# A change to a kernel

A Trainium2 kernel in Tile for eight cores. Each change is traced through the code before it is run; then its result is given, and at the end why.

## The inputs

From the reference program:

~~~python
kernel_name = 'mk_decoder_postln_d1_seqx_r2_33f22c'
~~~

The reference program's inputs, by name, type and shape, before any split over the cores:

~~~text
x: bfloat16 [8, 100, 512]
ctx_1024: bfloat16 [8, 722, 512]
L0_attn_key: bfloat16 [1024, 4, 512]
L0_attn_value: bfloat16 [1024, 4, 512]
L0_attn_u_w: bfloat16 [1024, 512]
L0_attn_u_b: bfloat16 [1024]
L0_attn_v_w: bfloat16 [1024, 512]
L0_attn_v_b: bfloat16 [1024]
L0_attn_o_w: bfloat16 [512, 1024]
L0_attn_o_b: bfloat16 [512]
L0_attn_pos: bfloat16 [8, 1023]
L0_attn_zero: bfloat16 [8, 1]
L0_attn_neg: bfloat16 [8, 1023]
L0_xattn_Wq: bfloat16 [512, 512]
L0_xattn_bq: bfloat16 [512]
L0_xattn_Wk: bfloat16 [512, 512]
L0_xattn_bk: bfloat16 [512]
L0_xattn_Wv: bfloat16 [512, 512]
L0_xattn_bv: bfloat16 [512]
L0_xattn_Wo: bfloat16 [512, 512]
L0_xattn_bo: bfloat16 [512]
L0_ffn_W1: bfloat16 [8, 2048, 512]
L0_ffn_W2: bfloat16 [8, 512, 2048]
L0_ffn_Wr: bfloat16 [8, 512]
~~~

## The kernel

This version passes the check below.

~~~python
from concourse import mybir
import concourse.bass as bass
C = ("core_a", "core_b", "hbm")
AF = mybir.ActivationFunctionType
OP = mybir.AluOpType
AX = mybir.AxisListType
ET = mybir.EngineType
BF = mybir.dt.bfloat16
F32 = mybir.dt.float32
GROUPS = [list(range(8))]
def input_shard_spec():
    return {
        "ctx_1024": (C, None, None),
        "L0_attn_u_w": (C, None),
        "L0_attn_u_b": (C,),
        "L0_attn_v_w": (C, None),
        "L0_attn_v_b": (C,),
        "L0_attn_o_w": (None, C),
        "L0_attn_pos": (C, None),
        "L0_attn_zero": (C, None),
        "L0_attn_neg": (C, None),
        "L0_xattn_Wq": (("core_a", "core_b"), "hbm"),
        "L0_xattn_Wk": (("core_a", "core_b"), "hbm"),
        "L0_xattn_Wv": (("core_a", "core_b"), "hbm"),
        "L0_ffn_W1": (C, None, None),
        "L0_ffn_W2": (C, None, None),
    }
def kernel(tc, ins, outs):
    nc = tc.nc
    out = outs[0]
    x = ins["x"]
    NB = 256
    EXPLN = "natural_log_exp_and_others"
    SILU = "silu_and_others"
    SYNC = mybir.DependencyInfo(mybir.DependencyClass.Sync, mybir.DependencyReason.DATA)
    with (
        tc.sbuf_pool(name="sb", bufs=1) as sb,
        tc.psum_pool(name="pa", bufs=5) as pa,
        tc.psum_pool(name="pt", bufs=3) as pt,
        tc.manual_schedule(engines={ET.PE, ET.Activation, ET.DVE}),
    ):
        V, S, G, T = nc.vector, nc.scalar, nc.gpsimd, nc.tensor
        def psA():
            return pa.tile([128, 512], F32, name="A", tag="A")
        def psF():
            return pt.tile([128, 512], F32, name="T", tag="T")
        def psT():
            return pt.tile([128, 1024], BF, name="T", tag="T")
        def mm(o, lhsT, rhs, start, stop, **kw):
            return T.matmul(o, lhsT=lhsT, rhs=rhs, start=start, stop=stop, skip_group_check=True, **kw)
        pid = nc.sync.partition_id()
        xt = sb.tile([128, 7, 512], BF, name="xt", tag="xt")
        def load_x(g0, g1):
            nc.sync.dma_start(out=xt[:, g0:g1, :], in_=x[:, 0:96, :].rearrange("n (b g) d -> b n g d", g=6)[:, :, g0:g1, :])
        uvw = sb.tile([128, 2, 512], BF, name="uvw")
        load_x(0, 2)
        nc.sync.dma_start(out=uvw[:, 0, :], in_=ins["L0_attn_u_w"][:, :])
        nc.sync.dma_start(out=uvw[:, 1, :], in_=ins["L0_attn_v_w"][:, :])
        load_x(2, 4)
        load_x(4, 6)
        nc.sync.dma_start(out=xt[0:32, 6, :], in_=x[:, 96:100, :].rearrange("n b d -> b n d"))
        wm = sb.tile([128, 3, 256], BF, name="wm")
        for i, k in enumerate("kvq"):
            nc.sync.dma_start(out=wm[:, i, :], in_=ins["L0_xattn_W" + k][:, :])
        ow = sb.tile([128, 4, 128], BF, name="ow")
        nc.sync.dma_start(out=ow[:], in_=ins["L0_attn_o_w"][:, :].rearrange("(t p) f -> p t f", p=128))
        ctx = sb.tile([100, 512], BF, name="ctx")
        nc.sync.dma_start(out=ctx[:], in_=ins["ctx_1024"][0, 0:100, :])
        xr = sb.tile([100, 512], BF, name="xr")
        nc.sync.dma_start(out=xr[:], in_=x[bass.ds(pid, 1), :, :].rearrange("o b d -> (o b) d"))
        rows = sb.tile([1, 5, 512], BF, name="rows")
        for i, k in enumerate(["L0_attn_o_b", "L0_xattn_bq", "L0_xattn_bk", "L0_xattn_bv", "L0_xattn_bo"]):
            nc.sync.dma_start(out=rows[0:1, i, :], in_=ins[k][:].unsqueeze(0))
        wr = sb.tile([8, 512], BF, name="wr")
        nc.sync.dma_start(out=wr[:], in_=ins["L0_ffn_Wr"][:, :])
        won = sb.tile([128, 4, 512], BF, name="won", tag="won")
        nc.sync.dma_start(out=won[:], in_=ins["L0_xattn_Wo"][:, :].rearrange("(t p) d -> p t d", p=128))
        w1 = sb.tile([128, 16, 512], BF, name="w1")
        w2 = sb.tile([128, 4, 2048], BF, name="w2")
        w1v = ins["L0_ffn_W1"][0].rearrange("(t p) d -> p t d", p=128)
        w2v = ins["L0_ffn_W2"][0].rearrange("(t p) f -> p t f", p=128)
        nc.sync.dma_start(out=w1[:, 0:4, :], in_=w1v[:, 0:4, :])
        idn = sb.tile([128, 128], BF, name="idn")
        G.memset(idn[:], 0.0)
        G.affine_select(out=idn[:], in_=idn[:], compare_op=OP.not_equal, fill=1.0, base=0,
                        pattern=[[-1, 128]], channel_multiplier=1)
        hk = sb.tile([64, 8, 8], BF, name="hk")
        G.memset(hk[:], 0.0)
        G.affine_select(out=hk[0:8], in_=hk[0:8], compare_op=OP.not_equal, fill=1.0, base=0,
                        pattern=[[1, 8], [-1, 8]], channel_multiplier=1)
        G.affine_select(out=hk[32:39], in_=hk[32:39], compare_op=OP.not_equal, fill=1.0, base=1,
                        pattern=[[-1, 8], [1, 8]], channel_multiplier=1)
        sel = sb.tile([64, 8, 16, 8], BF, name="sel")
        s8 = sb.tile([64, 8, 8], BF, name="s8")
        G.memset(s8[:], 0.0)
        G.affine_select(out=s8[:], in_=s8[:], compare_op=OP.not_equal, fill=1.0, base=0,
                        pattern=[[1, 8], [-1, 8]], channel_multiplier=0)
        tcol = sb.tile([64, 1], BF, name="tcol")
        V.memset(tcol[:], 0.0)
        G.dma_start(out=tcol[0:1, :], in_=ins["L0_attn_zero"][:, :])
        G.dma_start(out=tcol[1:8, :], in_=ins["L0_attn_pos"][0:1, 0:7].rearrange("o k -> k o"))
        G.dma_start(out=tcol[32:39, :], in_=ins["L0_attn_neg"][0:1, 0:7].rearrange("o k -> k o"))
        ubv = sb.tile([1, 256], BF, name="ubv")
        G.dma_start(out=ubv[:, 0:128], in_=ins["L0_attn_u_b"][:].unsqueeze(0))
        G.dma_start(out=ubv[:, 128:256], in_=ins["L0_attn_v_b"][:].unsqueeze(0))
        bm = sb.tile([128, 16, 8], BF, name="bm")
        G.memset(bm[:], 1.0)
        G.affine_select(out=bm[:], in_=bm[:], compare_op=OP.is_ge, fill=0.0, base=0,
                        pattern=[[-8, 16], [0, 8]], channel_multiplier=1)
        G.affine_select(out=bm[:], in_=bm[:], compare_op=OP.is_ge, fill=0.0, base=7,
                        pattern=[[8, 16], [0, 8]], channel_multiplier=-1)
        ones = sb.tile([128, 512], BF, name="ones")
        V.memset(ones[:], 1.0)
        eps = sb.tile([128, 2], F32, name="eps")
        V.memset(eps[:, 0:1], 1e-5)
        V.memset(eps[:, 1:2], 0.0)
        I100 = idn[0:100, 0:100]
        def warm(k, n=512):
            p = psA()
            for i in range(k):
                mm(p[:, 0:n], ones[:, 0:128], ones[:, 0:n], i == 0, i == k - 1)
        def bankA():
            return pa.tile([128, 1024], BF, name="A", tag="A")
        w1T = sb.tile([128, 64, 128], BF, name="w1T")
        w2T = sb.tile([128, 16, 512], BF, name="w2T")
        wtask = [0]
        def fill_pe(alloc=None, g=None):
            if g is None:
                g = wtask[0]
                wtask[0] += 1
            p = alloc() if alloc else psT()
            for i in range(8):
                f, k = 2 * (g % 8) + i // 4, i % 4
                src = w1[:, f, k * 128:(k + 1) * 128] if g < 8 else w2[:, k, f * 128:(f + 1) * 128]
                T.transpose(p[:, i * 128:(i + 1) * 128], src, idn[:])
            return g, p
        def fill_out(gp, eng):
            g, p = gp
            if g < 8:
                d = w1T[:, 8 * g:8 * g + 8, :].rearrange("p a b -> p (a b)")
            else:
                d = w2T[:, 2 * g - 16:2 * g - 14, :].rearrange("p a b -> p (a b)")
            if eng is S:
                S.copy(d, p[:])
            else:
                V.tensor_copy(d, p[:])
        def fill(eng, alloc=None):
            fill_out(fill_pe(alloc), eng)
        S.preload_act_table_set(EXPLN)
        warm(5)
        ss = sb.tile([128, 7], F32, name="ss")
        V.memset(ss[:], 1.0)
        rms = sb.tile([128, 7], F32, name="rms")
        rr = sb.tile([128, 7], F32, name="rr")
        rb = sb.tile([128, 7], BF, name="rb")
        xT = sb.tile([128, 7, 4, 128], BF, name="xT", tag="xT")
        uvT = sb.tile([128, 4, 2, 128], BF, name="uvT", tag="uvT")
        wmT = sb.tile([128, 768], BF, name="wmT")
        MT = [128] * 6 + [32]
        def sumsq(g, eng):
            m = MT[g]
            sq = sb.tile([128, 512], BF, name=f"sq{g % 4}")
            if eng is S:
                S.activation(out=sq[0:m], in_=xt[0:m, g, :], func=AF.Square, accum_out=ss[0:m, g:g + 1])
            else:
                V.scalar_tensor_tensor(out=sq[0:m], in0=xt[0:m, g, :], scalar=1.0, in1=xt[0:m, g, :],
                                       op0=OP.mult, op1=OP.mult, accum_out=ss[0:m, g:g + 1])
        def xtr(a):
            p = psT()
            n = 0
            for g in range(a, min(a + 2, 7)):
                m = MT[g]
                for k in range(4):
                    T.transpose(p[:, n:n + m], xt[0:m, g, k * 128:(k + 1) * 128], idn[0:m, 0:m])
                    n += m
            if a < 6:
                V.tensor_copy(xT[:, a:a + 2, :, :].rearrange("p a b c -> p (a b c)"), p[:])
            else:
                V.tensor_copy(xT[:, 6, :, 0:32], p[:, 0:128].rearrange("p (a b) -> p a b", a=4))
        puv = []
        def uv(g):
            m = MT[g]
            if g % 2 == 0:
                puv.append(psA())
            c = (g % 2) * 256
            for k in range(4):
                mm(puv[-1][0:m, c:c + 256], xT[:, g, k, 0:m], uvT[:, k, :, :], k == 0 and g % 2 == 0, False)
        V.tensor_copy(sel[:], s8[:].unsqueeze(2).to_broadcast([64, 8, 16, 8]))
        sumsq(0, S)
        xtr(0)
        p = psT()
        for w in range(2):
            for k in range(4):
                T.transpose(p[:, k * 256 + w * 128:k * 256 + w * 128 + 128], uvw[:, w, k * 128:(k + 1) * 128], idn[:])
        sumsq(1, S)
        V.tensor_copy(uvT[:].rearrange("p a b c -> p (a b c)"), p[:])
        sumsq(2, S)
        xtr(2)
        sumsq(3, S)
        sumsq(4, S)
        sumsq(6, S)
        sumsq(5, S)
        uv(0)
        xtr(4)
        uv(1)
        xtr(6)
        pw = psT()
        for a in range(3):
            for k in range(2):
                T.transpose(pw[:, (a * 2 + k) * 128:(a * 2 + k + 1) * 128], wm[:, a, k * 128:(k + 1) * 128], idn[:])
        uv(2)
        S.activation(out=rms[:], in_=ss[:], func=AF.Ln, bias=eps[:, 1:2], scale=1.0 / 512)
        S.activation(out=rms[:], in_=rms[:], func=AF.Exp, scale=0.5)
        S.preload_act_table_set(SILU)
        hkt = sb.tile([64, 8, 8], BF, name="hkt")
        tcf = sb.tile([64, 1], F32, name="tcf")
        V.tensor_copy(tcf[:], tcol[:])
        V.tensor_scalar(out=hkt[:], in0=hk[:], scalar1=tcf[:], scalar2=None, op0=OP.mult)
        V.tensor_scalar(out=rb[:], in0=rms[:], scalar1=1e-8, scalar2=None, op0=OP.add)
        V.tensor_scalar(out=rms[:], in0=rms[:], scalar1=1e-8, scalar2=None, op0=OP.add)
        V.reciprocal(out=rr[:], in_=rms[:])
        prb = psT()
        for g in range(7):
            T.transpose(prb[0:1, g * 128:g * 128 + MT[g]], rb[0:MT[g], g:g + 1], idn[0:MT[g], 0:MT[g]])
        rbT = sb.tile([1, 800], BF, name="rbT")
        V.tensor_copy(rbT[:, 0:512], prb[0:1, 0:512])
        V.tensor_copy(rbT[:, 512:800], prb[0:1, 512:800])
        uv(3)
        V.tensor_copy(wmT[:], pw[:, 0:768])
        def bias(g):
            m = MT[g]
            mm(puv[g // 2][0:m, (g % 2) * 256:(g % 2) * 256 + 256], rbT[0:1, g * 128:g * 128 + m], ubv[:], False, True)
        uvs = sb.tile([128, 7, 2, 128], BF, name="uvs")
        def silu(g):
            m = MT[g]
            S.activation(out=uvs[0:m, g, :, :], in_=puv[g // 2][0:m, (g % 2) * 256:(g % 2) * 256 + 256].rearrange("p (a b) -> p a b", a=2),
                         func=AF.Silu, scale=rr[0:m, g:g + 1])
        for g in range(4):
            bias(g)
            if g % 2:
                silu(g - 1)
                silu(g)
        p = psA()
        for n in range(8):
            mm(p[:, 0:8], sel[:, n, :, :].rearrange("p b n -> p (b n)"), hkt[:, n, :], n == 0, n == 7)
        TT = sb.tile([128, 128], BF, name="TT")
        V.tensor_tensor(out=TT[:].rearrange("p (b n) -> p b n", n=8), in0=p[:, 0:8].unsqueeze(1).to_broadcast([128, 16, 8]), in1=bm[:], op=OP.mult)
        wsum = sb.tile([8, 1], F32, name="wsum")
        V.tensor_reduce(out=wsum[:], in_=wr[:], axis=AX.X, op=OP.add)
        V.tensor_scalar(out=wsum[:], in0=wsum[:], scalar1=1.0 / 512, scalar2=None, op0=OP.mult)
        wc = sb.tile([8, 512], F32, name="wc")
        V.tensor_scalar(out=wc[:], in0=wr[:], scalar1=wsum[:], scalar2=None, op0=OP.subtract)
        wh = sb.tile([8, 2, 512], BF, name="wh")
        V.tensor_copy(wh[:, 0, :], wc[:])
        V.tensor_tensor(out=wh[:, 1, :], in0=wc[:], in1=wh[:, 0, :], op=OP.subtract)
        uv(4)
        uv(5)
        uv(6)
        for g in range(4, 7):
            bias(g)
            if g == 5:
                silu(4)
                silu(5)
        silu(6)
        def gather_w(h, stream):
            w = 512 if h == 0 else 256
            t = sb.tile([128, 8, w], BF, name=f"WT{h}", tag=f"WT{h}")
            with tc.collective(replica_groups=GROUPS, shared_outs=[t[:]], sems=1, stream=stream) as cc:
                inc = cc.remote_dma_broadcast_einops(t[:], wmT[:, 512 * h:512 * h + w], remote_sem=cc.sems[0], repeat="R p f -> S p R f")
                trig = cc.last_trigger
                cc.wait_inc(cc.sems[0], inc, acquire=[t[:]])
            return t, trig
        WT0, trig0 = gather_w(0, "wa")
        NEG = -1.0e30
        mask = sb.tile([100, 4, 100], BF, name="mask")
        G.memset(mask[:], 0.0)
        G.affine_select(out=mask[:], in_=mask[:], compare_op=OP.is_ge, fill=NEG, base=0,
                        pattern=[[0, 4], [-1, 100]], channel_multiplier=1)
        rm = sb.tile([128, 2, 100], BF, name="rm")
        G.memset(rm[:], 0.0)
        G.affine_select(out=rm[:], in_=rm[:], compare_op=OP.is_ge, fill=NEG, base=28,
                        pattern=[[0, 2], [1, 100]], channel_multiplier=-1)
        ce = sb.tile([128, 8, 100], BF, name="ce")
        G.memset(ce[:], 0.0)
        G.affine_select(out=ce[:], in_=ce[:], compare_op=OP.not_equal, fill=1.0, base=-28,
                        pattern=[[0, 8], [-1, 100]], channel_multiplier=1)
        G.affine_select(out=ce[0:32], in_=ce[0:32], compare_op=OP.not_equal, fill=1.0, base=0,
                        pattern=[[-1, 8], [0, 100]], channel_multiplier=1)
        um1 = sb.tile([100, 100], BF, name="um1")
        G.memset(um1[:], 0.0)
        G.affine_select(out=um1[:], in_=um1[:], compare_op=OP.is_gt, fill=-1.0, base=0,
                        pattern=[[1, 100]], channel_multiplier=-1)
        iota1 = sb.tile([100, NB], BF, name="iota1")
        G.iota(iota1[:], pattern=[[1, NB]], base=1, channel_multiplier=0, allow_small_or_imprecise_dtypes=True)
        nm = sb.tile([100, 2, 8], BF, name="nm")
        va = sb.tile([100, 16, 33], BF, name="va")
        G.memset(va[:, :, 32:33], 1.0)
        idn2 = sb.tile([100, 100], BF, name="idn2")
        G.tensor_scalar(out=idn2[:], in0=idn[0:100, 0:100], scalar1=2.0, scalar2=None, op0=OP.mult)
        zT = sb.tile([128, 8, 100], BF, name="zT", tag="zT")
        zv = zT[:, :, 0:96].rearrange("p n (b g) -> p g b n", g=6)
        for h in range(2):
            p = psA()
            pu = psT()
            for g in range(4 * h, min(4 * h + 4, 7)):
                m = MT[g]
                c = (g % 4) * 128
                mm(p[:, c:c + m], uvs[0:m, g, 1, :], TT[0:m, 0:m], g % 4 == 0, g in (3, 6))
                T.transpose(pu[:, c:c + m], uvs[0:m, g, 0, :], idn[0:m, 0:m])
            if h == 1:
                owT = sb.tile([128, 512], BF, name="owT")
                po = psT()
                for t in range(4):
                    T.transpose(po[:, t * 128:(t + 1) * 128], ow[:, t, :], idn[:])
                V.tensor_copy(owT[:], po[:, 0:512])
            ut = sb.tile([128, 512], BF, name=f"ut{h}", tag=f"ut{h}")
            if h == 0:
                V.tensor_copy(ut[:], pu[:, 0:512])
            else:
                S.copy(ut[:, 0:288], pu[:, 0:288])
                ctxT = sb.tile([128, 4, 100], BF, name="ctxT")
                pc = psT()
                for k in range(4):
                    T.transpose(pc[:, k * 100:(k + 1) * 100], ctx[:, k * 128:(k + 1) * 128], I100)
                S.copy(ctxT[:].rearrange("p a b -> p (a b)"), pc[:, 0:400])
            n = 4 if h == 0 else 2
            V.tensor_tensor(out=zv[:, 4 * h:4 * h + n, :, :], in0=p[:, 0:n * 128].rearrange("p (g b n) -> p g b n", g=n, n=8),
                            in1=ut[:, 0:n * 128].rearrange("p (g b n) -> p g b n", g=n, n=8), op=OP.mult)
            if h == 1:
                V.tensor_tensor(out=zT[:, :, 96:100].rearrange("p n b -> p b n"), in0=p[:, 256:288].rearrange("p (b n) -> p b n", n=8),
                                in1=ut[:, 256:288].rearrange("p (b n) -> p b n", n=8), op=OP.mult)
        p = psA()
        for i in range(3):
            for t in range(4):
                mm(p[:, i * 4 + t:i * 4 + t + 1], rows[0:1, (1, 2, 4)[i], t * 128:(t + 1) * 128], ones[0:1, 0:1], i == 0 and t == 0, False)
        cols = sb.tile([128, 12], F32, name="cols")
        V.tensor_copy(cols[:], p[:, 0:12])
        bocol = sb.tile([128, 4], BF, name="bocol")
        V.tensor_copy(bocol[:], p[:, 8:12])
        fill(V)
        part = sb.tile([100, 2, 8, 256], BF, name="part", tag="part")
        for h in range(2):
            for n in range(0, 8, 2):
                p = psA()
                for j in range(2):
                    mm(p[0:100, 256 * j:256 * j + 256], zT[:, n + j, :], owT[:, 256 * h:256 * h + 256], j == 0, j == 1)
                d = part[:, h, n:n + 2, :]
                i = p[0:100, :].rearrange("p (a b) -> p a b", a=2)
                if n % 4 == 0:
                    S.copy(d, i)
                else:
                    V.tensor_copy(d, i)
        S.preload_act_table_set(EXPLN)
        def exchange(src, dst, stream=None):
            with tc.collective(replica_groups=GROUPS, shared_outs=[d[:] for d in dst], sems=len(dst), stream=stream) as cc:
                for h in range(len(dst)):
                    inc = cc.remote_dma_broadcast_einops(dst[h][:], src[h], remote_sem=cc.sems[h], rearrange="R p S f -> S p R f")
                trig = cc.last_trigger
                for h in range(len(dst)):
                    cc.wait_inc(cc.sems[h], inc, acquire=[dst[h][:]])
            return trig
        rec1 = [sb.tile([100, 8, 256], BF, name=f"rec1{h}", tag=f"rec1{h}") for h in range(2)]
        trig1 = exchange([part[:, h, :, :] for h in range(2)], rec1)
        WT1, trig2 = gather_w(1, "wb")
        WTv = [w[:].rearrange("p (t u) (a k c) -> p t u a k c", u=2, a=a, k=2) for a, w in ((2, WT0), (1, WT1))]
        def wT(w, k):
            return WTv[w // 2][:, :, k // 2, w % 2, k % 2, :]
        for i in range(1, 8):
            if i < 4:
                d = nc.sync.dma_start(out=w1[:, 4 * i:4 * i + 4, :], in_=w1v[:, 4 * i:4 * i + 4, :])
            else:
                j = i - 4
                d = nc.sync.dma_start(out=w2[:, :, 512 * j:512 * j + 512], in_=w2v[:, :, 512 * j:512 * j + 512])
            tc.add_manual_dep(d.ins, trig1.ins.name, SYNC, reason="after the exchange")
        lnc = [0]
        def layernorm(p, dst, mid=None, pre=None, w=256):
            i = lnc[0]
            lnc[0] += 1
            st = sb.tile([100, 2, 6], F32, name=f"st{i}")
            mv = sb.tile([100, 2], F32, name=f"mv{i}")
            sc = sb.tile([100, 2], F32, name=f"sc{i}")
            V.bn_stats(out=st[:, 0, :], in_=p[0][0:100, 0:w])
            V.bn_stats(out=st[:, 1, :], in_=p[1][0:100, 0:512 - w])
            V.bn_aggr(out=mv[:], in_=st[:])
            if pre:
                pre()
            S.activation(out=sc[:, 1:2], in_=mv[:, 1:2], func=AF.Ln, bias=eps[0:100, 0:1], scale=1.0)
            S.activation(out=sc[:, 0:1], in_=sc[:, 1:2], func=AF.Exp, scale=-0.5)
            V.scalar_tensor_tensor(out=sc[:, 1:2], in0=mv[:, 0:1], scalar=-1.0, in1=sc[:, 0:1], op0=OP.mult, op1=OP.mult)
            if mid:
                mid(sc[:, 0:1])
            for a, b, q in ((0, w, 0), (w, 512, 1)):
                if q == 0 and not mid:
                    V.tensor_scalar(out=dst[:, a:b], in0=p[q][0:100, 0:b - a], scalar1=mv[:, 0:1], scalar2=sc[:, 0:1], op0=OP.subtract, op1=OP.mult)
                else:
                    S.activation(out=dst[:, a:b], in_=p[q][0:100, 0:b - a], func=AF.Identity, bias=sc[:, 1:2], scale=sc[:, 0:1])
        def acc2(terms):
            ps = [psA(), psA()]
            return ps, lambda h, a, b: [mm(ps[h][0:100, 0:256], terms[i][0], terms[i][1][:, 256 * h:256 * h + 256] if len(terms[i]) == 2 else terms[i][1][h][:, terms[i][2], :], i == 0, i == len(terms) - 1) for i in range(a, b)]
        kT = sb.tile([128, 4, 100], BF, name="kT")
        p = psA()
        for t in range(4):
            for k in range(4):
                mm(p[:, t * 100:(t + 1) * 100], wT(0, k)[:, t, :], ctxT[:, k, :], t == 0 and k == 0, t == 3 and k == 3)
        V.tensor_tensor(out=kT[:], in0=p[:, 0:400].rearrange("p (a b) -> p a b", a=4),
                        in1=cols[:, 4:8].unsqueeze(2).to_broadcast([128, 4, 100]), op=OP.add)
        terms = [(ones[0:1, 0:100], rows[0:1, 0, :]), (idn2[:], xr[:])] + [(I100, rec1, r) for r in range(8)]
        px, add = acc2(terms)
        p = psA()
        add(0, 0, 1)
        add(1, 0, 1)
        mm(p[0:100, :], ones[0:1, 0:100], rows[0:1, 3, :], True, False)
        add(0, 1, 2)
        add(1, 1, 2)
        for k in range(4):
            mm(p[0:100, :], ctxT[:, k, :], wT(1, k), False, k == 3)
        S.copy(va[:, :, 0:32], p[0:100, :].rearrange("p (h d) -> p h d", h=16))
        woT = sb.tile([128, 4, 512], BF, name="woT")
        def wo_part(h, copy):
            p = psT()
            for k in range(2):
                for t in range(4):
                    T.transpose(p[:, k * 512 + t * 128:k * 512 + t * 128 + 128], won[:, t, (2 * h + k) * 128:(2 * h + k) * 128 + 128], idn[:])
            copy(woT[:, 2 * h:2 * h + 2, :].rearrange("p a b -> p (a b)"), p[:])
        add(0, 2, 10)
        add(1, 2, 10)
        DA = 384
        PC = ((0, DA), (DA, 512))
        ov = [sb.tile([100, 8, b - a], BF, name=f"ov{a}", tag=("part", "rec11")[h]) for h, (a, b) in enumerate(PC)]
        ovr = [sb.tile([100, 8, b - a], BF, name=f"ovr{a}", tag=("xt", "rec10")[h]) for h, (a, b) in enumerate(PC)]
        wcT = sb.tile([128, 4, 2, 8], BF, name="wcT")
        p = psT()
        for k in range(4):
            for h in range(2):
                T.transpose(p[:, (2 * k + h) * 8:(2 * k + h) * 8 + 8], wh[:, h, k * 128:(k + 1) * 128], idn[0:8, 0:8])
        pwc = p
        ps = []
        def s_mask():
            ps.append(psA())
            mm(ps[-1][0:100, 0:400], I100, mask[:].rearrange("p a b -> p (a b)"), True, False)
        for i in range(2):
            s_mask()
        for t in ov:
            G.memset(t[:].rearrange("p a b -> p (a b)").bitcast(F32), 0.0)
        fl = fill_pe()
        x1 = sb.tile([100, 512], BF, name="x1")
        layernorm(px, x1, pre=lambda: V.tensor_copy(wcT[:].rearrange("p a b c -> p (a b c)"), pwc[:, 0:64]))
        fill_out(fl, S)
        pM = psF()
        for i in range(4):
            for k in range(4):
                for h in range(2):
                    mm(pM[:, 8 * i:8 * i + 8], won[:, k, i * 128:(i + 1) * 128], wcT[:, k, h, :], i == k == h == 0, False)
        for k in range(4):
            for h in range(2):
                mm(pM[0:1, 32:40], bocol[:, k:k + 1], wcT[:, k, h, :], False, k == 3 and h == 1)
        mT = sb.tile([128, 4, 2, 8], BF, name="mT")
        bw = sb.tile([1, 2, 8], BF, name="bw")
        pm = pM[:, 0:32].rearrange("p (a b) -> p a b", a=4)
        V.tensor_copy(mT[:, :, 0, :], pm)
        V.tensor_copy(bw[:, 0, :], pM[0:1, 32:40])
        V.tensor_tensor(out=mT[:, :, 1, :], in0=pm, in1=mT[:, :, 0, :], op=OP.subtract)
        V.tensor_tensor(out=bw[:, 1, :], in0=pM[0:1, 32:40], in1=bw[:, 0, :], op=OP.subtract)
        def transpose4(src, dst):
            p = psT()
            for k in range(4):
                T.transpose(p[:, k * 100:(k + 1) * 100], src[:, k * 128:(k + 1) * 128], I100)
            V.tensor_copy(dst[:].rearrange("p a b -> p (a b)"), p[:, 0:400])
        x1T = sb.tile([128, 4, 100], BF, name="x1T")
        transpose4(x1, x1T)
        for i in range(2):
            s_mask()
        wo_part(0, S.copy)
        qT = sb.tile([128, 4, 100], BF, name="qT")
        p = [psA(), psF()]
        for k in range(4):
            for t in range(4):
                c = (t % 3) * 100
                mm(p[t // 3][:, c:c + 100], wT(2, k)[:, t, :], x1T[:, k, :], t % 3 == 0 and k == 0, t in (2, 3) and k == 3)
        V.tensor_tensor(out=qT[:, 0:3, :], in0=p[0][:, 0:300].rearrange("p (a b) -> p a b", a=3),
                        in1=cols[:, 0:3].unsqueeze(2).to_broadcast([128, 3, 100]), op=OP.add)
        S.activation(out=qT[:, 3, :], in_=p[1][:, 0:100], func=AF.Identity, bias=cols[:, 3:4], scale=1.0)
        fill(S)
        PT = sb.tile([100, 16, 100], BF, name="PT")
        pst = []
        def s_max(i):
            V.tensor_reduce(out=nm[:, i // 2, 4 * (i % 2):4 * (i % 2) + 4], in_=ps[i][0:100, 0:400].rearrange("p (a b) -> p a b", a=4),
                            axis=AX.X, op=OP.max, negate=True)
        def s_part(i, reduce=True):
            q = slice(32 * i, 32 * i + 32)
            for t in range(4):
                mm(ps[i][0:100, t * 100:(t + 1) * 100], qT[q, t, :], kT[q, t, :], False, t == 3, tile_position=(32 * i, 0))
            if reduce:
                s_max(i)
        def st_part(i):
            q = slice(32 * i, 32 * i + 32)
            p = psA()
            pst.append(p)
            for t in range(4):
                mm(p[0:100, t * 100:(t + 1) * 100], kT[q, t, :], qT[q, t, :], t == 0, False, tile_position=(32 * i, 0))
        def nm_part(h):
            p = psT()
            T.transpose(p[0:8, 0:100], nm[:, h, :], I100)
            V.tensor_copy(rm[0:8, h, :], p[0:8, 0:100])
        def exp_part(i):
            p = pst[i]
            for t in range(4):
                mm(p[0:100, t * 100:(t + 1) * 100], ce[:, 4 * (i % 2) + t, :], rm[:, i // 2, :], False, t == 3)
            S.activation(out=PT[:, 4 * i:4 * i + 4, :], in_=p[0:100, 0:400].rearrange("p (a b) -> p a b", a=4),
                         func=AF.Exp, scale=1.0 / 32 ** 0.5)
        at = sb.tile([100, 16, 32], BF, name="at")
        atv = at[:].rearrange("p (t i) d -> p i t d", i=4)
        rs = sb.tile([100, 16], F32, name="rs")
        def pv_part(g):
            p = psA()
            for e in range(8):
                i, t = (8 * g + e) // 4, e % 4
                mm(p[0:100, e * 33:(e + 1) * 33], PT[:, 8 * g + e, :], va[:, 4 * t + i, :], e == 0, e == 7)
            pv = p[0:100, 0:264].rearrange("p (i t d) -> p i t d", i=2, t=4)
            rsv = rs[:, 8 * g:8 * g + 8].rearrange("p (i t) -> p i t", i=2)
            V.reciprocal(out=rsv, in_=pv[:, :, :, 32])
            V.tensor_tensor(out=atv[:, 2 * g:2 * g + 2, :, :], in0=pv[:, :, :, 0:32],
                            in1=rsv.unsqueeze(3).to_broadcast([100, 2, 4, 32]), op=OP.mult)
        s_part(0)
        s_part(1)
        s_part(2)
        s_part(3, False)
        st_part(0)
        wo_part(1, S.copy)
        st_part(1)
        st_part(2)
        nm_part(0)
        warm(3, 256)
        exp_part(0)
        exp_part(1)
        st_part(3)
        s_max(3)
        nm_part(1)
        warm(1)
        plg = psF()
        px = [psA(), psA()]
        mm(plg[0:100, 0:8], ones[0:1, 0:100], bw[:, 0, :], True, False)
        mm(plg[0:100, 0:8], ones[0:1, 0:100], bw[:, 1, :], False, False)
        for h in range(2):
            mm(px[h][0:100, 0:256], ones[0:1, 0:100], rows[0:1, 4, 256 * h:256 * h + 256], True, False)
        warm(1)
        exp_part(2)
        exp_part(3)
        pv_part(0)
        for h in range(2):
            mm(px[h][0:100, 0:256], I100, x1[:, 256 * h:256 * h + 256], False, False)
        for h in range(2):
            for k in range(4):
                mm(plg[0:100, 0:8], x1T[:, k, :], wcT[:, k, h, :], False, False)
        pv_part(1)
        fill(S)
        atT = sb.tile([128, 4, 100], BF, name="atT")
        transpose4(at[:].rearrange("p h d -> p (h d)"), atT)
        fill(S)
        for h in range(2):
            for k in range(4):
                mm(px[h][0:100, 0:256], atT[:, k, :], woT[:, k, 256 * h:256 * h + 256], False, k == 3)
        for h in range(2):
            for k in range(4):
                mm(plg[0:100, 0:8], atT[:, k, :], mT[:, k, h, :], False, h == 1 and k == 3)
        lg = sb.tile([100, 8], F32, name="lg")
        mx = sb.tile([100, 8], F32, name="mx")
        ld = sb.tile([100, 8], F32, name="ld")
        tk = sb.tile([100, 8], F32, name="tk")
        ex = sb.tile([100, 8], F32, name="ex")
        def router_top():
            V.tensor_copy(lg[:], plg[0:100, 0:8])
            V.max(out=mx[:], in_=lg[:])
            V.tensor_scalar(out=ld[:], in0=lg[:], scalar1=mx[:, 0:1], scalar2=None, op0=OP.subtract)
            V.tensor_scalar(out=tk[:], in0=lg[:], scalar1=mx[:, 1:2], scalar2=None, op0=OP.is_ge)
        def router_exp(rstd):
            S.activation(out=ex[:], in_=ld[:], func=AF.Exp, scale=rstd)
        x2 = sb.tile([100, 512], BF, name="x2")
        layernorm(px, x2, mid=router_exp, pre=router_top)
        gu = sb.tile([100, 8], F32, name="gu")
        gs = sb.tile([100, 1], F32, name="gs")
        V.scalar_tensor_tensor(out=gu[:], in0=tk[:], scalar=1.0, in1=ex[:], op0=OP.mult, op1=OP.mult, accum_out=gs[:])
        V.reciprocal(out=gs[:], in_=gs[:])
        gt = sb.tile([100, 8], F32, name="gt")
        V.tensor_scalar(out=gt[:], in0=gu[:], scalar1=gs[:], scalar2=None, op0=OP.mult)
        ge = sb.tile([100, 8], F32, name="ge")
        with tc.collective(replica_groups=GROUPS, shared_outs=[ge[:]], sems=1, stream="g") as cc:
            inc = cc.remote_dma_broadcast_einops(ge[:].unsqueeze(2), gt[:].unsqueeze(2), remote_sem=cc.sems[0], rearrange="R p S f -> S p R f")
            cc.wait_inc(cc.sems[0], inc, acquire=[ge[:]])
        xg = sb.tile([100, 8, 512], BF, name="xg", tag="xg")
        with tc.collective(replica_groups=GROUPS, shared_outs=[xg[:]], sems=1) as cc:
            inc = cc.remote_dma_broadcast_einops(xg[:], x2[:], remote_sem=cc.sems[0], repeat="R p f -> S p R f")
            cc.wait_inc(cc.sems[0], inc, acquire=[xg[:]])
        fill(V)
        fill(S)
        fill(V, bankA)
        fill(S, bankA)
        fill(S)
        mkb = sb.tile([100, 2, 8], BF, name="mkb")
        V.tensor_scalar(out=mkb[:, 0, :], in0=ge[:], scalar1=0.0, scalar2=None, op0=OP.is_gt)
        V.tensor_tensor_scan(out=mkb[:, 1, :], data0=ones[0:100, 0:8], data1=mkb[:, 0, :], initial=0.0, op0=OP.mult, op1=OP.add)
        p = psA()
        mm(p[0:100, 0:8], um1[:], mkb[:, 0, :], True, False)
        mm(p[0:100, 0:8], ones[0:100, 0:100], mkb[:, 1, :], False, False)
        mm(p[0:1, 8:9], mkb[:, 1, 7:8], ones[0:100, 0:1], False, True)
        ps1 = sb.tile([100, 8], F32, name="ps1")
        V.scalar_tensor_tensor(out=ps1[:], in0=p[0:100, 0:8], scalar=1.0, in1=mkb[:, 0, :], op0=OP.add, op1=OP.mult)
        cnt = sb.tile([1, 1], mybir.dt.int32, name="cnt")
        S.copy(cnt[:], p[0:1, 8:9])
        fill(S)
        fill(S, bankA)
        Pm = sb.tile([100, 8, NB], BF, name="Pm")
        order = [2, 0, 1, 3, 4, 5, 6, 7]
        wid = lambda j: min(100 * (j + 1), NB)
        for j in order:
            V.tensor_scalar(out=Pm[:, j, :], in0=iota1[:], scalar1=ps1[:, j:j + 1], scalar2=None, op0=OP.is_equal)
        S.preload_act_table_set(SILU)
        PmT = sb.tile([128, 2, 800], BF, name="PmT")
        pp = [psT(), psT()]
        for j in order:
            for m in range(2):
                T.transpose(pp[m][:, j * 100:(j + 1) * 100], Pm[:, j, m * 128:(m + 1) * 128], I100)
        for m in range(2):
            V.tensor_copy(PmT[:, m, :], pp[m][:, 0:800])
        gb = sb.tile([100, 8, 2], BF, name="gb")
        V.tensor_copy(gb[:, :, 0], ge[:])
        V.tensor_tensor(out=gb[:, :, 1], in0=ge[:], in1=gb[:, :, 0], op=OP.subtract)
        xgT = sb.tile([128, 4, NB], BF, name="xgT", tag="xgT")
        pg = [psA() for _ in range(4)]
        for j in order:
            for k in range(4):
                w = wid(j)
                mm(pg[k][:, 0:w], xg[:, j, k * 128:(k + 1) * 128], Pm[:, j, 0:w], j == order[0], j == order[-1])
        for k in range(4):
            if k % 2:
                S.copy(xgT[:, k, :], pg[k][:, 0:NB])
            else:
                V.tensor_copy(xgT[:, k, :], pg[k][:, 0:NB])
        pgs = psA()
        for m in range(2):
            for j in range(m, 8):
                mm(pgs[:, 2 * m:2 * m + 2], Pm[:, j, m * 128:(m + 1) * 128], gb[:, j, :], m == j == 0, j == 7)
        gsl = sb.tile([128, 2], F32, name="gsl")
        V.tensor_reduce(out=gsl[:], in_=pgs[:, 0:4].rearrange("p (m h) -> p m h", m=2), axis=AX.X, op=OP.add)
        for g in range(4):
            fill(V, bankA if g == 3 else None)
        assert wtask[0] == 16, wtask
        NX = 128
        count = nc.values_load(cnt[0:1, 0:1], min_val=0, max_val=800)
        def over():
            js = range(2, 8)
            Px = sb.tile([100, 8, NX], BF, name="Px", tag="uvT")
            for j in js:
                V.tensor_scalar(out=Px[:, j, :], in0=iota1[:, 0:NX], scalar1=psx[:, j:j + 1], scalar2=None, op0=OP.is_equal)
            p = psA()
            for j in js:
                for k in range(4):
                    mm(p[:, k * NX:(k + 1) * NX], xg[:, j, k * 128:(k + 1) * 128], Px[:, j, :], j == js[0] and k == 0, j == js[-1] and k == 3)
            gx = sb.tile([128, 4, NX], BF, name="gx", tag="ut0")
            V.tensor_copy(gx[:].rearrange("p a b -> p (a b)"), p[:])
            pT = psT()
            for j in js:
                T.transpose(pT[:, j * 100:(j + 1) * 100], Px[:, j, :], I100)
            PxT = sb.tile([128, 800], BF, name="PxT", tag="zT")
            V.tensor_copy(PxT[:, 200:800], pT[:, 200:800])
            p = psA()
            for j in js:
                mm(p[:, 0:2], Px[:, j, :], gb[:, j, :], j == js[0], j == js[-1])
            gslx = sb.tile([128, 1], F32, name="gslx")
            V.tensor_reduce(out=gslx[:], in_=p[:, 0:2], axis=AX.X, op=OP.add)
            hs = sb.tile([NX, 2048], BF, name="hs", tag="WT1")
            hx = sb.tile([128, 16, NX], BF, name="hx", tag="won")
            w1k = w1T[:].rearrange("p (f k) c -> p k f c", k=4)
            for g in range(4):
                p = psA()
                for k in range(4):
                    mm(p[:], gx[:, k, :], w1k[:, k, 4 * g:4 * g + 4, :], k == 0, k == 3)
                S.activation(out=hs[:, 512 * g:512 * g + 512], in_=p[:], func=AF.Silu)
            for g in range(2):
                p = psT()
                for f in range(8):
                    T.transpose(p[:, f * 128:(f + 1) * 128], hs[:, (8 * g + f) * 128:(8 * g + f + 1) * 128], idn[:])
                V.tensor_copy(hx[:, 8 * g:8 * g + 8, :].rearrange("p a b -> p (a b)"), p[:])
            p = psA()
            for f in range(16):
                mm(p[:], hx[:, f, :], w2T[:, f, :], f == 0, f == 15)
            yx = sb.tile([128, 512], BF, name="yx", tag="ut1")
            V.tensor_scalar(out=yx[:], in0=p[:], scalar1=gslx[:], scalar2=None, op0=OP.mult)
            for j in js:
                p = psA()
                mm(p[0:100, :], PxT[:, j * 100:(j + 1) * 100], yx[:], True, True)
                for h, (a, b) in enumerate(PC):
                    V.tensor_tensor(out=ov[h][:, j, :], in0=p[0:100, a:b], in1=ov[h][:, j, :], op=OP.add)
            V.tensor_scalar(out=psx[:], in0=psx[:], scalar1=float(NX), scalar2=None, op0=OP.subtract)
        with tc.If(count > NB):
            psx = sb.tile([100, 8], F32, name="psx")
            V.tensor_scalar(out=psx[:], in0=ps1[:], scalar1=float(NB), scalar2=None, op0=OP.subtract)
            with tc.For_i(NB, count, NX):
                over()
        exchange([t[:] for t in ov], ovr)
        hT = sb.tile([128, 16, NB], BF, name="hT", tag="hT")
        for g in range(8):
            p = psA()
            for i in range(2):
                f = 2 * g + i
                for k in range(4):
                    mm(p[:, i * NB:(i + 1) * NB], w1T[:, f * 4 + k, :], xgT[:, k, :], i == 0 and k == 0, i == 1 and k == 3)
            S.activation(out=hT[:, 2 * g:2 * g + 2, :], in_=p[:].rearrange("p (a b) -> p a b", a=2), func=AF.Silu)
        y = [sb.tile([128, 2, b - a], BF, name=f"y{a}") for a, b in PC]
        snd = [sb.tile([100, 8, b - a], BF, name=f"snd{a}", tag=("xT", "sndb")[h]) for h, (a, b) in enumerate(PC)]
        rec2 = [sb.tile([100, 8, b - a], BF, name=f"rec2{a}", tag=("xg", "rec2b")[h]) for h, (a, b) in enumerate(PC)]
        def down(h, m):
            a, b = PC[h]
            p = psA()
            for f in range(16):
                mm(p[:, 0:b - a], hT[:, f, m * 128:(m + 1) * 128], w2T[:, f, a:b], f == 0, f == 15)
            if m == 0:
                V.tensor_scalar(out=y[h][:, m, :], in0=p[:, 0:b - a], scalar1=gsl[:, m:m + 1], scalar2=None, op0=OP.mult)
            else:
                S.activation(out=y[h][:, m, :], in_=p[:, 0:b - a], func=AF.Copy, scale=gsl[:, m:m + 1])
        def tok(m, j):
            return PmT[:, m, j * 100:(j + 1) * 100]
        down(0, 0)
        down(0, 1)
        S.preload_act_table_set(EXPLN)
        down(1, 0)
        for j in range(8):
            p = psA()
            for m in range(min(j, 1) + 1):
                mm(p[0:100, 0:DA], tok(m, j), y[0][:, m, :], m == 0, m == min(j, 1))
            if j % 2:
                V.tensor_copy(snd[0][:, j, :], p[0:100, 0:DA])
            else:
                S.copy(snd[0][:, j, :], p[0:100, 0:DA])
        down(1, 1)
        pb = [psA(), psA()]
        for m in range(2):
            for j in range(m, 8):
                c = (j % 4) * 128
                mm(pb[j // 4][0:100, c:c + 128], tok(m, j), y[1][:, m, :], m == 0 and j % 4 == 0, m == 1 and j % 4 == 3)
        for q in range(2):
            d = snd[1][:, 4 * q:4 * q + 4, :]
            i = pb[q][0:100, :].rearrange("p (a b) -> p a b", a=4)
            if q == 0:
                V.tensor_copy(d, i)
            else:
                S.copy(d, i)
        exchange([t[:] for t in snd], rec2)
        px = [psA(), psA()]
        for h, (a, b) in enumerate(PC):
            mm(px[h][0:100, 0:b - a], I100, x2[:, a:b], True, False)
        for h, (a, b) in enumerate(PC):
            for r in range(8):
                mm(px[h][0:100, 0:b - a], I100, ovr[h][:, r, :], False, False)
        for h, (a, b) in enumerate(PC):
            for r in range(8):
                mm(px[h][0:100, 0:b - a], I100, rec2[h][:, r, :], False, r == 7)
        x3 = sb.tile([100, 512], BF, name="x3")
        layernorm(px, x3, w=DA)
        fin = sb.tile([100, 8, 512], BF, name="fin", tag="hT")
        with tc.collective(replica_groups=GROUPS, shared_outs=[fin[:]], sems=1) as cc:
            inc = cc.remote_dma_broadcast_einops(fin[:], x3[:], remote_sem=cc.sems[0], repeat="R p f -> S p R f")
            cc.wait_inc(cc.sems[0], inc, acquire=[fin[:]])
        ov = out[:, :, :].rearrange("n b d -> b n d")
        nc.sync.dma_start(out=ov[:, 0:4, :], in_=fin[:, 0:4, :])
        S.dma_start(out=ov[:, 4:8, :], in_=fin[:, 4:8, :])
~~~

## The check

Each version is built for the chip and then run in the instruction-level simulator with its race detector on. The run must end, and the outputs must be finite and agree with the reference within bounds. A version can fail by a data race, a semaphore race, a deadlock, NaN or inf, wrong values, a read of memory that it has not written, or a refusal by the build. The simulator fills memory that was never written with NaN and refuses most reads of bytes that still belong to an earlier tile. Tile gives a tile its slot at its first write; tiles of one tag take their slots in the order in which the code first writes them, while other ready work may be reordered; a deadlock over slots is found when the kernel is built.

## Change 1, to the kernel above

~~~diff
--- before.py
+++ after.py
@@ -625,6 +625,7 @@
         gb = sb.tile([100, 8, 2], BF, name="gb")
         V.tensor_copy(gb[:, :, 0], ge[:])
         V.tensor_tensor(out=gb[:, :, 1], in0=ge[:], in1=gb[:, :, 0], op=OP.subtract)
+        count = nc.values_load(cnt[0:1, 0:1], min_val=0, max_val=800)
         xgT = sb.tile([128, 4, NB], BF, name="xgT", tag="xgT")
         pg = [psA() for _ in range(4)]
         for j in order:
@@ -642,28 +643,27 @@
                 mm(pgs[:, 2 * m:2 * m + 2], Pm[:, j, m * 128:(m + 1) * 128], gb[:, j, :], m == j == 0, j == 7)
         gsl = sb.tile([128, 2], F32, name="gsl")
         V.tensor_reduce(out=gsl[:], in_=pgs[:, 0:4].rearrange("p (m h) -> p m h", m=2), axis=AX.X, op=OP.add)
-        for g in range(4):
-            fill(V, bankA if g == 3 else None)
+        fls = [fill_pe(bankA if i > 1 else None) for i in range(4)]
         assert wtask[0] == 16, wtask
         NX = 128
-        count = nc.values_load(cnt[0:1, 0:1], min_val=0, max_val=800)
         def over():
             js = range(2, 8)
+            pq = [psA(), psA()]
+            pT = psT()
             Px = sb.tile([100, 8, NX], BF, name="Px", tag="uvT")
             for j in js:
                 V.tensor_scalar(out=Px[:, j, :], in0=iota1[:, 0:NX], scalar1=psx[:, j:j + 1], scalar2=None, op0=OP.is_equal)
-            p = psA()
+            p = pq[0]
             for j in js:
                 for k in range(4):
                     mm(p[:, k * NX:(k + 1) * NX], xg[:, j, k * 128:(k + 1) * 128], Px[:, j, :], j == js[0] and k == 0, j == js[-1] and k == 3)
             gx = sb.tile([128, 4, NX], BF, name="gx", tag="ut0")
             V.tensor_copy(gx[:].rearrange("p a b -> p (a b)"), p[:])
-            pT = psT()
             for j in js:
                 T.transpose(pT[:, j * 100:(j + 1) * 100], Px[:, j, :], I100)
             PxT = sb.tile([128, 800], BF, name="PxT", tag="zT")
             V.tensor_copy(PxT[:, 200:800], pT[:, 200:800])
-            p = psA()
+            p = pq[1]
             for j in js:
                 mm(p[:, 0:2], Px[:, j, :], gb[:, j, :], j == js[0], j == js[-1])
             gslx = sb.tile([128, 1], F32, name="gslx")
@@ -672,22 +672,22 @@
             hx = sb.tile([128, 16, NX], BF, name="hx", tag="won")
             w1k = w1T[:].rearrange("p (f k) c -> p k f c", k=4)
             for g in range(4):
-                p = psA()
+                p = pq[g % 2]
                 for k in range(4):
                     mm(p[:], gx[:, k, :], w1k[:, k, 4 * g:4 * g + 4, :], k == 0, k == 3)
                 S.activation(out=hs[:, 512 * g:512 * g + 512], in_=p[:], func=AF.Silu)
             for g in range(2):
-                p = psT()
+                p = pT
                 for f in range(8):
                     T.transpose(p[:, f * 128:(f + 1) * 128], hs[:, (8 * g + f) * 128:(8 * g + f + 1) * 128], idn[:])
                 V.tensor_copy(hx[:, 8 * g:8 * g + 8, :].rearrange("p a b -> p (a b)"), p[:])
-            p = psA()
+            p = pq[0]
             for f in range(16):
                 mm(p[:], hx[:, f, :], w2T[:, f, :], f == 0, f == 15)
             yx = sb.tile([128, 512], BF, name="yx", tag="ut1")
             V.tensor_scalar(out=yx[:], in0=p[:], scalar1=gslx[:], scalar2=None, op0=OP.mult)
             for j in js:
-                p = psA()
+                p = pq[j % 2]
                 mm(p[0:100, :], PxT[:, j * 100:(j + 1) * 100], yx[:], True, True)
                 for h, (a, b) in enumerate(PC):
                     V.tensor_tensor(out=ov[h][:, j, :], in0=p[0:100, a:b], in1=ov[h][:, j, :], op=OP.add)
@@ -695,9 +695,13 @@
         with tc.If(count > NB):
             psx = sb.tile([100, 8], F32, name="psx")
             V.tensor_scalar(out=psx[:], in0=ps1[:], scalar1=float(NB), scalar2=None, op0=OP.subtract)
+            for fl in fls:
+                fill_out(fl, V)
             with tc.For_i(NB, count, NX):
                 over()
         exchange([t[:] for t in ov], ovr)
+        for fl in fls:
+            fill_out(fl, V)
         hT = sb.tile([128, 16, NB], BF, name="hT", tag="hT")
         for g in range(8):
             p = psA()
~~~

### Trace

1. Hunks in order.
 - Hunk 1: `count = nc.values_load(cnt[0:1, 0:1], ...)` moves from after the four last fills to just after `gb`.
 - Hunk 2: four `fill(...)` calls become `fls = [fill_pe(bankA if i > 1 else None) ...]`, which runs only the PE half. The PSUM tiles are two of tag "T" and two of tag "A".
 - Hunks 2 and 3: inside `over()`, `pq = [psA(), psA()]` and one `pT = psT()` replace the fresh tiles.
 - Hunk 4: `fill_out(fl, V)` runs for all four inside the `If` before the loop, and again for all four after `exchange([t[:] for t in ov], ovr)`.

2. Moved load: is `cnt` written before it is read? `S.copy(cnt[:], p[0:1, 8:9])` stands before `Pm`, and the load now stands after `gb`. The matmul into `p[0:1, 8:9]` reads `mkb` and `ones`, so nothing below the load feeds it. The tile `cnt` has its own name with bufs=1 and no later writer. `count` is first used at `tc.If(count > NB)`, below the load. The engines stall a little earlier at most, and no cycle arises.

3. Task numbering. Fills are taken in order: 0 after `bocol`; 1 as `fl`; 2 after `qT`; 3 after `pv_part(1)`; 4 after `transpose4(at...)`; 5 to 9 after the `xg` collective; 10 and 11 after `cnt`. The list comprehension takes g=12, 13, 14, 15, so `assert wtask[0] == 16` holds. With g ≥ 8 the source is `w2` and the destination is `w2T[:, 2g-16:2g-14]`: rows 8-9, 10-11, 12-13 and 14-15. `w1T` was already full after g=7.

4. PSUM slots at the new fills. Tag "T" has 3 slots. `pp[0]` and `pp[1]` are read by the `PmT` copies, which stand earlier in the DVE order. Tasks 12 and 13 then hold two slots and one stays free. Tag "A" has 5: `pg[0..3]` and `pgs` fill all five. Task 14 needs a slot, and the first freed is a `pg` slot, once its `xgT` copy (S or V) has run. Those copies precede in both engine orders and depend only on the `pg` matmuls. Task 15 takes another. The rest are `pg` slots and `pgs`, freed by the `gsl` reduction, which leaves 3 "A" slots. No DVE instruction ahead of these reads waits on a fill transpose.

5. Do the slots suffice inside the loop? `over()` needs two "A" tiles against 3 free, and one "T" tile against 1 free. `pq[0]` is first written by the `xg`×`Px` matmuls and `pq[1]` by the `gb` matmuls, matching their order of creation. The "T" tile is first written by the `Px` transposes. None needs the release of an `fls` tile, so holding those four across the loop closes no cycle.

6. Reuse of `pq` by hand.
 - `pq[0]` gets the gathered x and is copied to `gx`. `pq[1]` columns 0:2 are reduced to `gslx`.
 - g=0 writes `pq[0]` after the `gx` copy, which g=0 also needs as operand. g=1 writes `pq[1]` after the reduce. g=2 writes `pq[0]` after the Silu of g=0, and g=3 `pq[1]` after that of g=1.
 - The `w2T` product goes to `pq[0]` after Silu g=2 and is read into `yx`.
 - j=2 writes `pq[0]` after `yx`; j=3 writes `pq[1]` after Silu g=3; j=4 waits for the two adds of j=2; j=7 uses `pq[1]`.
 These are write-after-read pairs within a named tile, and Tile tracks RAW, WAR and WAW from the access history and emits the semaphores.

7. Written-bits after the reuse. Each group opens with start True: `j == js[0] and k == 0`, `j == js[0]`, `k == 0`, `f == 0`, and `True, True`. The Trainium skill's PSUM page states that the first matmul of a group clears the bits of the whole bank on the quadrants written, so old columns neither add in nor survive where rewritten. For the gathered x, the start is only at k=0; columns of k=1..3 find clear bits and overwrite. Groups in one bank never overlap in time here. Output rows in `j` groups are 0:100, and only `p[0:100, a:b]` is read. No stale value is consumed.

8. Reuse of `pT`. The first use writes columns 200:800 and reads exactly 200:800. Then each g writes eight blocks of 128, all 1024 bf16 columns, and reads `p[:]`. All blocks are contiguous and even in length. The second g waits for the first copy by the tile's WAR edge. Size is 2048 bytes, one bank.

9. Is `w2T` complete before use? In the taken branch `fill_out(fl, V)` for all four stands before `tc.For_i`, so `w2T[:, f, :]` for f=0..15 is filled before the loop's matmuls. In the branch not taken, the unconditional `fill_out` after the exchange stands before `down`, the first outside reader. In the taken branch rows 8..15 are written twice with the same bytes. That second read needs the PSUM contents intact: the four tiles have accessors after the `If`, so their release follows those and no `pq` or `pT` may take their banks.

10. Could the wait on the PE transposes live only inside the skipped branch, leaving the later DVE read unordered? Tile states that it makes all semaphores, and its `If` is a discrete unit. The printed base has the same shape of dependence: PE reads DVE-filled `w2T` in the branch and again in `down`. No printed line shows the builder losing such a wait; some residual doubt stays with this place.

11. After the `If`: `hT` groups use 3 free "A" slots at first. PE waits on Silu, which waits on nothing of DVE's fills; the DVE fills wait on completed transposes and on any `w2T` reads of the loop. Tasks 14 and 15 then release two more for `down`. `pb` and `px` come later with all five available. The exchange needs `ov`, written by the memset and the loop only, so moving DVE copies below it blocks nothing.

12. Operands: DVE copies PSUM bf16 to SBUF bf16, as `fill(V)` did. DVE reads and PE writes at the same time fall in different banks, because live tiles are separate 2 KiB tiles. New names `pq` and `fls` are bound before use; the rebinding of `fl` harms no later reader, and `ov` becomes the output view only at the end.

13. Weighing: slots, bits, fill coverage and the moved load all close. The riskiest new access is the second DVE read of the four fill tiles after a conditional that also read them; the tiles' own later accessors keep the banks alive, and Tile's tracked edges order it. The forecast is a pass.

Verdict before the run: it passes the check (chance of passing: 85 in 100).

### Result

The version passed the check.

## Why change 1 passed

A near version deadlocked:

~~~text
concourse.bass_interp.DeadlockException: Deadlock detected!
Tile A_1155 (needed by I-1136, BassTileLoopBlock from kernel.py::699) is waiting for a slot of tag 'A' (without tag= or offset=, a tile's tag is its name) of pool 'pa' (bufs=5); only 1 of that tag's slots is held (by A_1120), but this control-flow block can't start until as many are free as its body uses.
If the tiles on a line above must be live at the same time, raise bufs= for their tag or give some of them another tag.
Core 0, ins I-1762, BassTileRelease from test.py::544 deadlocked waiting for instruction I-1152, InstTensorScalarPtr from kernel.py::653 to complete in instruction I-1762
[cut]
~~~

From that version to this one:

~~~diff
--- before.py
+++ after.py
@@ -644,13 +644,15 @@
         gsl = sb.tile([128, 2], F32, name="gsl")
         V.tensor_reduce(out=gsl[:], in_=pgs[:, 0:4].rearrange("p (m h) -> p m h", m=2), axis=AX.X, op=OP.add)
-        fls = [fill_pe(bankA if i == 3 else None) for i in range(4)]
+        fls = [fill_pe(bankA if i > 1 else None) for i in range(4)]
         assert wtask[0] == 16, wtask
         NX = 128
         def over():
             js = range(2, 8)
+            pq = [psA(), psA()]
+            pT = psT()
             Px = sb.tile([100, 8, NX], BF, name="Px", tag="uvT")
             for j in js:
                 V.tensor_scalar(out=Px[:, j, :], in0=iota1[:, 0:NX], scalar1=psx[:, j:j + 1], scalar2=None, op0=OP.is_equal)
-            p = psA()
+            p = pq[0]
             for j in js:
                 for k in range(4):
@@ -658,10 +660,9 @@
             gx = sb.tile([128, 4, NX], BF, name="gx", tag="ut0")
             V.tensor_copy(gx[:].rearrange("p a b -> p (a b)"), p[:])
-            pT = psT()
             for j in js:
                 T.transpose(pT[:, j * 100:(j + 1) * 100], Px[:, j, :], I100)
             PxT = sb.tile([128, 800], BF, name="PxT", tag="zT")
             V.tensor_copy(PxT[:, 200:800], pT[:, 200:800])
-            p = psA()
+            p = pq[1]
             for j in js:
                 mm(p[:, 0:2], Px[:, j, :], gb[:, j, :], j == js[0], j == js[-1])
@@ -672,14 +673,14 @@
             w1k = w1T[:].rearrange("p (f k) c -> p k f c", k=4)
             for g in range(4):
-                p = psA()
+                p = pq[g % 2]
                 for k in range(4):
                     mm(p[:], gx[:, k, :], w1k[:, k, 4 * g:4 * g + 4, :], k == 0, k == 3)
                 S.activation(out=hs[:, 512 * g:512 * g + 512], in_=p[:], func=AF.Silu)
             for g in range(2):
-                p = psT()
+                p = pT
                 for f in range(8):
                     T.transpose(p[:, f * 128:(f + 1) * 128], hs[:, (8 * g + f) * 128:(8 * g + f + 1) * 128], idn[:])
                 V.tensor_copy(hx[:, 8 * g:8 * g + 8, :].rearrange("p a b -> p (a b)"), p[:])
-            p = psA()
+            p = pq[0]
             for f in range(16):
                 mm(p[:], hx[:, f, :], w2T[:, f, :], f == 0, f == 15)
@@ -687,5 +688,5 @@
             V.tensor_scalar(out=yx[:], in0=p[:], scalar1=gslx[:], scalar2=None, op0=OP.mult)
             for j in js:
-                p = psA()
+                p = pq[j % 2]
                 mm(p[0:100, :], PxT[:, j * 100:(j + 1) * 100], yx[:], True, True)
                 for h, (a, b) in enumerate(PC):
~~~

The riskiest place is the PSUM count of the loop block while the four `fls` tiles stay live across it. The rule comes from the message: a "control-flow block can't start until as many are free as its body uses".

The near version allocated "A" afresh inside `over()`: the gathered x, the `gslx` sums, four `g` tiles, the `w2T` product and one per `j`. That is far more than the tag's five slots, and the message has the block waiting with one slot held and four free, so the body counted all `bufs=5`. The held slot, `A_1120`, is the fill that `fill_pe(bankA if i == 3 else None)` put in `pa`. Its release waits for the `fill_out` after the exchange, behind the loop, so the block could never start. The other three fills held all three "T" slots, which the body's `psT()` calls also need, though the printed part of the message names only "A".

Here `pq = [psA(), psA()]` caps the body at two "A" slots. `bankA if i > 1` holds two, leaving three free. `pT = psT()` caps "T" at one; tasks 12 and 13 hold two of three. Both tags fit.

In the passing kernel the loop body was as greedy, but each `fill(V, ...)` copied its tile out at once, so no fill tile was held when the block started.

Reuse of `pq` and `pT` stays sound: the readers of one use are tracked before the next write, each matmul group in `pq` opens with a start, and the bf16 transposes into `pT` overwrite all that is read. The chip was not run.

The trace in hindsight. Steps 4 and 5 decided it: two "A" and one "T" needed, three and one free. Step 5 sets the body's whole need per tag against the free slots, which is what the block-wide rule in the message asks. Step 11 says "Tasks 14 and 15 then release two more for `down`" and is consistent with the code. Step 10's doubt, that a wait taken only inside the `If` might be lost for the later DVE read, is answered by the pass only for the arm that the run took, and which arm that was is not printed.

To carry over. When tiles that a Tile loop or `If` does not itself use stay live across it because their reads move behind it, count per tag the slots they hold and add the slots that the block's body uses (at most `bufs`, however many tiles it allocates in turn); the sum must fit `bufs`, since the block's whole need must be met from the other slots before it starts.
